# A change to a kernel

A Trainium2 kernel in raw Bass. Each change is traced through the code before it is run; then its result is given, and at the end why.

## The inputs

The reference program's inputs, by name, type and shape:

~~~text
x: float32 [8, 512, 256]
ctx_1024: float32 [8, 512, 256]
L0_attn_Wq: float32 [256, 512]
L0_attn_Wk: float32 [256, 512]
L0_attn_Wv: float32 [256, 512]
L0_attn_Wo: float32 [512, 256]
L0_ffn_kernel: float32 [256, 256]
L0_ffn_bias: float32 [256]
L0_ffn_a: float32 [256, 16]
L0_ffn_b: float32 [16, 256]
~~~

## The kernel

This version passes the check below. Parts that the changes do not touch are left out, as marked.

~~~python
from contextlib import ExitStack
import concourse.bass as bass
from concourse import mybir
F32 = mybir.dt.float32
F32R = mybir.dt.float32r
BF16 = mybir.dt.bfloat16
ALU = mybir.AluOpType
ACT = mybir.ActivationFunctionType
AX_X = mybir.AxisListType.X
P = 128
MASKED = -1.0e30
EPS = 1e-5
QMAX = 7.0
ROUND = 1.5 * 2.0 ** 23
class Count:
    def __init__(self, turn, per_batch):
        self.turn, self.per_batch, self.total = turn, per_batch, 0
    def up(self, n=1):
        self.total += n
        return self.now()
    def now(self, back=0):
        value = self.total - back
        if self.turn.reg is None:
            return value
        assert value > 0
        return (self.turn.reg - self.turn.first) * self.per_batch + value
# ... lines 27 to 29 left out
    def count(self, per_batch):
        self.counts.append(Count(self, per_batch))
        return self.counts[-1]
    def batches(self, eng, body, n_batch):
        first, after = 3, n_batch - 2
        for i in range(-1, first):
            body(i, i)
        before = [c.total for c in self.counts]
# ... lines 38 to 46 left out
def wait(eng, sem, value):
    if not isinstance(value, int) or value > 0:
        eng.wait_ge(sem, value)
def wait_apart(eng, long_past, *waits):
    for _, value in waits:
        if not isinstance(value, int):
            eng.compute_val(value)
    eng.wait_ge(long_past, 1)
    for sem, value in waits:
        wait(eng, sem, value)
def decoder_layer(nc, x, ctx_in, wq, wk, wv, wo, ffn_w, ffn_bias, ffn_a, ffn_b, out):
    N_BATCH, T, C = x.shape
    W = wq.shape[1]
    NH = 16
    D = W // NH
    HD = C // NH
    G = 4
    NG = NH // G
    NT = T // P
    CC = C // P
    RANK = ffn_a.shape[1]
    SLOTS = 4
    STACK = 3 * D
# ... lines 70 to 76 stand in the diff
    CHUNKS = NH // 4
    COFF = [4 * 4 * HD * (j * (j + 1) // 2) for j in range(CHUNKS + 1)]
    x_t = x.rearrange("b (t p) c -> b p t c", p=P)
    ctx_t = ctx_in.rearrange("b (t p) c -> b p t c", p=P)
    out_t = out.rearrange("b (t p) c -> b p t c", p=P)
    def ok(b):
        return 0 <= b < N_BATCH
    with ExitStack() as ctx:
# ... lines 85 to 90 left out
        stack_q = sb("stack_q", [P, SLOTS, G, T], F32R)
        stack_k = sb("stack_k", [P, SLOTS, G, T], F32R)
# ... lines 93 to 96 left out
        values = sb("values", [P, SLOTS, NT, P])
# ... lines 98 to 100 left out
        w_hi = sb("w_hi", [P, CC, 3 * W], F32R)
        w_lo = sb("w_lo", [P, CC, 3 * W], F32R)
        wo_sb = sb("wo_sb", [P, NG, C])
        seg_max = sb("seg_max", [P, G, NT])
        neg_max = sb("neg_max", [P, 2, G, NT])
        max_row = sb("max_row", [G * NT, 2, P], F32R)
# ... lines 107 to 110 left out
        x1 = sb("x1", [P, NT, C])
        x1n = sb("x1n", [P, NT, C])
        ctx_sb = sb("ctx_sb", [P, NT, C])
        x2 = sb("x2", [P, NT, C])
# ... lines 115 to 118 left out
        wf_hi = sb("wf_hi", [P, CC, C], F32R)
        wf_lo = sb("wf_lo", [P, CC, C], F32R)
# ... lines 121 to 135 left out
        ident = sb("ident", [P, P])
# ... lines 137 to 139 left out
        ones = sb("ones", [P, P])
        minus_half, minus_one, eps = sb("minus_half", [P, NT]), sb("minus_one", [P, NT]), sb("eps", [P, NT])
        head_mask = sb("head_mask", [P, NH, NH], BF16)
        bias_bc = sb("bias_bc", [P, C])
        scal = sb("scal", [P, 8])
        late_scores = x_in[:, 0, :].rearrange("p (q k) -> p q k", k=NH)
        flat = prod[:, :, :].rearrange("p a n -> p (a n)")
        w_raw = flat[:, 0:CC * 3 * W].rearrange("p (c n) -> p c n", c=CC)
        fw_raw = flat[:, CC * 3 * W:CC * 3 * W + CC * C].rearrange("p (c n) -> p c n", c=CC)
        fw_q = flat[:, CC * 3 * W + CC * C:CC * 3 * W + 2 * CC * C].rearrange("p (c n) -> p c n", c=CC)
        a_raw = x2n[:, 0, 0:CC * RANK].rearrange("p (c r) -> p c r", c=CC)
        a_t = x2n[0:RANK, 1, 0:C]
        b_raw = x2n[0:RANK, 2, 0:C]
        bias_row = x2n[0:1, 3, 0:C]
        max_line = x2[0:1, 0, 0:P]
        max_bank = [psum(f"max_bank{n}", [P, T]) for n in range(2)]
        exp_bank = [psum(f"exp_bank{n}", [P, T]) for n in range(2)]
        misc = [psum(f"misc{n}", [P, T]) for n in range(2)]
        acc_bank = psum("acc_bank", [P, T])
        sum_bank = psum("sum_bank", [P, T])
        w_loaded, wo_loaded, small_loaded = sem("w_loaded"), sem("wo_loaded"), sem("small_loaded")
        x_loaded, x1_loaded = sem("x_loaded"), sem("x1_loaded")
        ctx_loaded = [sem(f"ctx_loaded{t}") for t in range(NT)]
        const_ready, ones_ready = sem("const_ready"), sem("ones_ready")
        w_hi_ready, w_lo_ready = sem("w_hi_ready"), sem("w_lo_ready")
        wf_hi_ready, wf_ready = sem("wf_hi_ready"), sem("wf_ready")
        setup_pe, setup_dve, setup_act = sem("setup_pe"), sem("setup_dve"), sem("setup_act")
        ln_stats = [sem(f"ln{n}_stats") for n in range(3)]
        ln_scale = [sem(f"ln{n}_scale") for n in range(3)]
        ln_done = [sem(f"ln{n}_done") for n in range(3)]
# ... lines 170 to 173 left out
        v_psum, v_ready = sem("v_psum"), sem("v_ready")
        stacked, max_stacked = sem("stacked"), sem("max_stacked")
        max_scored, max_taken, max_ready = sem("max_scored"), sem("max_taken"), sem("max_ready")
        max_psum, max_row_ready = sem("max_psum"), sem("max_row_ready")
        exp_scored, exp_done, pv_done = sem("exp_scored"), sem("exp_done"), sem("pv_done")
# ... lines 179 to 188 left out
        x2_ready, x1_kept, yb_ready = sem("x2_ready"), sem("x1_kept"), sem("yb_ready")
# ... lines 190 to 197 left out
        def query_units():
            for h in range(G):
                yield [(h, 3, 0, T)], (3 * P, 1, 0)
            for h in range(G):
                yield [(h, 2, 0, 3 * P), (h, 0, 3 * P, P)], (2 * P, 2, P)
            for h in range(0, G, 2):
                yield [(h, 1, 0, 2 * P), (h + 1, 1, 2 * P, 2 * P)], (P, 2, 2 * P)
        KEY_UNITS, QUERY_UNITS = list(key_units()), list(query_units())
        assert len(KEY_UNITS) == len(QUERY_UNITS) == UNITS
        def stages(i, g):
            def group(ahead):
# ... lines 209 to 218 stand in the diff
        def tiles(i, g):
            def tile(back):
                b, t = divmod(g - back, NT)
                return (b - 1, t) if ok(i + b - 1) else None
# ... lines 223 to 229 left out
        def score_products(engine, t, chunks):
            for j in chunks:
                keys = 4 * (j + 1)
                last = engine.tensor_tensor(
                    qk_prod[:, COFF[j]:COFF[j + 1]].rearrange("p (q k d) -> p q k d", q=4, d=HD),
                    x1n[:, t, 4 * j * HD:4 * (j + 1) * HD].rearrange("p (q o d) -> p q o d", o=1, d=HD)
                    .to_broadcast([P, 4, keys, HD]),
                    ctx_sb[:, t, 0:keys * HD].rearrange("p (o k d) -> p o k d", o=1, d=HD)
# ... lines 238 to 249 stand in the diff
            return w[:, c, 0:2 * W].rearrange("p (n d h) -> p n d h", h=G, d=D)
        def first_rows(w):
            return w[:, 0:2 * NG:NG, :, :]
        def other_rows(w, which):
            return w[:, which * NG + 1:(which + 1) * NG, :, :]
        @block.sync
        def _(sp):
            turn = Turn()
            n_x_used = turn.count(CC)
            n_hi, n_lo = turn.count(2 * NG), turn.count(2 * NG)
            n_free = turn.count(UNITS * NG)
# ... lines 261 to 267 left out
            sp.dma_start(wo_sb[:, :, :], wo.rearrange("(g p) n -> p g n", p=P)).then_inc(wo_loaded, 16)
            sp.dma_start(fw_raw, ffn_w.rearrange("(c p) n -> p c n", p=P)).then_inc(small_loaded, 16)
            sp.dma_start(a_raw, ffn_a.rearrange("(c p) r -> p c r", p=P)).then_inc(small_loaded, 16)
            sp.dma_start(b_raw, ffn_b).then_inc(small_loaded, 16)
            sp.dma_start(bias_row, ffn_bias.rearrange("(o n) -> o n", o=1)).then_inc(small_loaded, 16)
            def body(i, b):
                for g in range(NG):
                    st = stages(i, g)
                    if g == 1 and ok(i + 2):
                        wait_apart(sp, const_ready, (xt_psum, n_x_used.up(CC)))
                        sp.dma_start(x_in[:, :, :], x_t[b + 2]).then_inc(x_loaded, 16)
                    if g == 3 and ok(i - 3):
                        wait_apart(sp, const_ready, (y_ready, n_y.up(CC)))
                        sp.dma_start(out_t[b - 3], y_sb[:, :, :]).then_inc(y_stored, 16)
                        n_stored.up(16)
                    if ok(i - 1):
                        wait_apart(sp, const_ready, (hpv_prod, n_pv.up() - NT))
                        sp.dma_start(ctx_sb[:, g, :], ctx_t[b - 1, :, g, :]).then_inc(ctx_loaded[g], 16)
                    if st["A"]:
                        s = st["A"][1]
                        wait_apart(sp, const_ready, (exp_scored, n_free.up(UNITS) - UNITS * SLOTS))
# ... lines 289 to 291 left out
                        wait_apart(sp, const_ready, (qk_hi_ready, n_hi.up()))
                        stack(stack_q, 0, q_hi)
                        stack(stack_q, 2, q_hi)
                        wait_apart(sp, const_ready, (qk_lo_ready, n_lo.up()))
                        stack(stack_q, 1, q_lo)
                        wait_apart(sp, const_ready, (qk_hi_ready, n_hi.up()))
                        stack(stack_k, 0, k_hi)
                        stack(stack_k, 1, k_hi)
                        wait_apart(sp, const_ready, (qk_lo_ready, n_lo.up()))
                        stack(stack_k, 2, k_lo)
                    if g == 0 and ok(i - 1):
                        if ok(i - 2):
                            wait_apart(sp, const_ready, (x1_kept, n_kept.up()))
                        sp.dma_start(x1[:, :, :], x_t[b - 1]).then_inc(x1_loaded, 16)
            turn.batches(sp, body, N_BATCH)
            sp.wait_ge(y_stored, n_stored.now())
        @block.tensor
        def _(pe):
            turn = Turn()
            n_ln = [turn.count(LN_PARTS), None, turn.count(LN_PARTS)]
# ... lines 312 to 317 stand in the diff
            n_max_bank, n_max_ready = turn.count(UNITS * NG), turn.count(NG)
            n_exp_bank, n_probs, n_v = turn.count(UNITS * NG), turn.count(UNITS * NG), turn.count(NG)
            n_acc, n_attn = turn.count(NG), turn.count(NG)
            def take(bank, reader, count):
                for s, c, total in readers[bank]:
                    wait(pe, s, c.now(c.total - total))
                count.up()
                readers[bank][:] = [(reader, count, count.total)]
                return misc[bank]
            def last_readers():
                readers[0][:] = [(v_ready, r_v, r_v.total)]
                readers[1][:] = [(attn_ready, r_attn, r_attn.total)]
            def mm(*args, **kw):
# ... lines 331 to 358 stand in the diff
                    last = nc.tensor.transpose(bank[:, t * P:(t + 1) * P], src[:, t, c * P:(c + 1) * P], ident[:, :])
                last.then_inc(sem_out, 1)
            def project_qk(g, which):
                bank = take(which, qk_lo_ready, r_lo)
                n = 0
                for c in range(CC):
                    for wpart, xpart in split_terms(w_hi, w_lo, xt_hi, xt_lo):
                        last = mm(bank[:, :], wpart[:, c, which * W + g * P:which * W + (g + 1) * P],
# ... lines 367 to 369 left out
            def project_v(pair, half):
                bank = take(1 - half, v_ready, r_v)
                for t in range(2):
                    tok = (2 * half + t) * P
                    n = 0
                    for c in range(CC):
                        for wpart, xpart in split_terms(w_hi, w_lo, xt_hi, xt_lo):
                            last = mm(bank[:, t * 2 * P:(t + 1) * 2 * P], xpart[:, c, tok:tok + P],
                                      wpart[:, c, 2 * W + pair * 2 * P:2 * W + (pair + 1) * 2 * P],
                                      start=(n == 0), stop=(n == 5))
                            n += 1
                last.then_inc(v_psum, 1)
            def scores(bank, unit, lhs, rhs, slot, rows, key_side, done):
                parts, (col, count, step) = unit
                for n, (h, blk, at, width) in enumerate(parts):
                    first = blk * P if key_side else 0
                    mm(bank[:, at:at + width], lhs[0:rows, slot, h, blk * P:(blk + 1) * P],
                       rhs[0:rows, slot, h, first:first + width], start=(n == 0), stop=False,
                       skip_group_check=True)
                mask = mask_k if key_side else mask_q
                if count == 1:
                    o, m = bank[:, col:col + P], mask[:, :]
                else:
                    o = bank[:, :].rearrange("p (a n) -> p a n", n=P)[:, col // P:col // P + step // P + 1:step // P, :]
                    m = mask[:, None, :].to_broadcast([P, 2, P])
                mm(o, ident_b[:, :], m, start=False, stop=True, skip_group_check=True).then_inc(done, 1)
            def attend(units, slot, first_tile):
# ... lines 397 to 410 left out
                last.then_inc(pv_done, len(units))
            def output_projection(half):
                bank = take(half, x1_added, r_x1)
# ... lines 414 to 419 left out
            def ffn(half):
                bank = take(half, y_ready, r_y)
                for t in range(2):
                    tok = (2 * half + t) * P
                    k = 0
                    for c in range(CC):
                        for xpart, wpart in split_terms(x2t_hi, x2t_lo, wf_hi, wf_lo):
                            last = mm(bank[:, t * C:(t + 1) * C], xpart[:, c, tok:tok + P],
# ... lines 428 to 430 left out
            def body(i, b):
                if 1 <= i < N_BATCH:
                    last_readers()
                for g in range(NG):
                    st = stages(i, g)
                    first_tile = UNITS * g
                    if (i, g) == (-1, 1):
# ... lines 438 to 461 stand in the diff
                        if st["C"]:
                            if n == 3:
                                if g % 2 == 0:
                                    pe.wait_ge(v_ready, n_v.up(2))
                                wait(pe, acc_saved, n_acc.up() - 1)
                            if n in (3, 5, 7, 9):
                                attend((n - 3, n - 2), st["C"][1], first_tile)
                        if g == 1 and ok(i - 1) and n == 0:
                            output_projection(1)
                        if st["A"] and n in (1, 2) and (i, g) != FIRST_PASS:
# ... lines 472 to 497 stand in the diff
                        if g == 0 and ok(i + 1) and n in (7, 8):
                            if n == 7:
                                pe.wait_ge(ln_done[0], n_ln[0].up(LN_PARTS))
                            transpose_tokens(x_in, xt_psum, n - 7, xt_ready, r_xt)
                        if g == 0 and ok(i - 1) and n == 9:
                            pe.wait_ge(attn_ready, n_attn.up(NG))
                            output_projection(0)
                        if g == 1 and ok(i - 3) and n in (7, 8):
                            if n == 7:
                                pe.wait_ge(ln_done[2], n_ln[2].up(LN_PARTS))
                            transpose_tokens(x2n, x2t_psum, n - 7, x2t_ready, r_x2t)
                        if g == 2 and ok(i - 3) and n in (7, 8):
                            if n == 7:
                                pe.wait_ge(x2t_ready, n_x2t.up(CC))
                            ffn(n - 7)
            pe.wait_ge(const_ready, 1)
            turn.batches(pe, body, N_BATCH)
        @block.scalar
        def _(act):
            turn = Turn()
            n_ln = [turn.count(1), turn.count(1), turn.count(1)]
            n_ln2, n_lo = turn.count(LN_PARTS), turn.count(2 * NG)
            n_xt, n_x2t, n_yb = turn.count(CC), turn.count(CC), turn.count(1)
            n_qk, n_staged = turn.count(2 * NG), turn.count(16 * STACK_DMAS * NG)
            n_v, n_values = turn.count(NG), turn.count(UNITS * NG)
            n_row, n_row_free = turn.count(NG), turn.count(16 * NG)
            n_exp, n_saved, n_norm = turn.count(UNITS * NG), turn.count(UNITS * NG), turn.count(NG)
            n_x1n, n_shift = turn.count(NT), turn.count(NT)
            def copy(dst, src):
                return nc.scalar.activation(dst, src, ACT.Identity)
            def layernorm(which, src, dst, part):
# ... lines 529 to 533 left out
                last.then_inc(ln_done[which], 1)
            nc.scalar.preload_act_table_set("natural_log_exp_and_others")
            layernorm(0, x_in, x_in, 0)
            layernorm(0, x_in, x_in, 1)
            act.wait_ge(w_loaded, 48)
# ... lines 539 to 544 stand in the diff
                        last = copy(other_rows(by_row(w_hi, c), which), other_rows(by_head(w_raw, c), which))
                last.then_inc(w_hi_ready, 1)
                copy(w_hi[:, :, 2 * W:], w_raw[:, :, 2 * W:]).then_inc(w_hi_ready, 1)
            def body(i, b):
# ... lines 549 to 555 stand in the diff
                            nc.scalar.activation(probs[:, (UNITS * g + n) % PTR, :], exp_bank[n % 2][:, :],
                                                 ACT.Exp, scale=SCALE).then_inc(exp_done, 1)
                        if attended and n == (0 if late(i, g) else 1):
                            act.wait_ge(h_shifted, n_shift.up())
                            if was_late(i, g):
                                act.wait_ge(hpv_prod, n_shift.now(1))
                            src = late_scores if was_late(i, g) else head_probs[:, :, :]
                            nc.scalar.activation(head_probs[:, :, :], src, ACT.Exp,
                                                 scale=SCALE).then_inc(h_exp, 1)
                        if st["N"] and n == 2:
                            act.wait_ge(pv_done, n_saved.up(UNITS))
# ... lines 567 to 572 stand in the diff
                            if n == 1:
                                wait(act, stacked, n_staged.up(16 * STACK_DMAS) - 16 * STACK_DMAS)
# ... lines 575 to 588 stand in the diff
                                act.wait_ge(qk_lo_ready, n_lo.now())
                            elif (i, g) == (N_BATCH - 1, 1):
                                act.wait_ge(x1_added, CC * (N_BATCH - 1))
                            elif (i, g) == (N_BATCH - 1, 2):
                                act.wait_ge(x2t_ready, CC * (N_BATCH - 3))
                            elif (i, g) == (N_BATCH - 1, 3):
                                act.wait_ge(y_ready, CC * (N_BATCH - 3))
                            else:
                                act.wait_ge(attn_ready, n_norm.now(1))
                            for half in (0, 1):
                                src = log_sum[(1 - half) * 2 * D:(2 - half) * 2 * D, :]
# ... lines 600 to 612 stand in the diff
                            if n == 5:
                                wait(act, hqk_prod, n_x1n.up(NT) - NT)
                            layernorm(1, x1, x1n, n - 5)
                        if g == 0 and ok(i + 1) and n in (7, 8):
                            act.wait_ge(xt_psum, n_xt.up())
                            copy(xt_hi[:, n - 7, :], misc[n - 7][:, :]).then_inc(xt_hi_ready, 1)
# ... lines 619 to 634 stand in the diff
        @block.vector
        def _(dve):
            turn = Turn()
            n_own = turn.count(3 + NT)
            n_x, n_x1 = turn.count(16), turn.count(16)
            n_scale = [turn.count(1), turn.count(1), turn.count(1)]
            n_hi, n_xt, n_x2t = turn.count(2 * NG), turn.count(CC), turn.count(CC)
            n_scored, n_row = turn.count(UNITS * NG), turn.count(NG)
            n_inv = turn.count(NG)
            n_wo, n_y, n_yb = turn.count(CC), turn.count(CC), turn.count(1)
            n_prod, n_masked, n_exp = turn.count(NT), turn.count(NT), turn.count(NT)
            n_pv, n_kept, n_norm = turn.count(NT), turn.count(1), turn.count(NT)
            def own(ins):
                ins.then_inc(dve_own, 1)
                dve.wait_ge(dve_own, n_own.up())
            def f32(ap):
# ... lines 651 to 665 stand in the diff
                vec.tensor_reduce(scal[:, 0:1], fw_flat, axis=AX_X, op=ALU.max,
# ... lines 667 to 689 stand in the diff
                for t in (2 * part, 2 * part + 1):
                    last = vec.bn_stats(ln_raw[:, which, t, :], src[:, t, :])
                if part == 0:
                    return
                last.then_inc(dve_own, 1)
                dve.wait_ge(dve_own, n_own.up())
                vec.tensor_copy(touched[:, which, :], ln_raw[:, which, 0, 0:1])
                for t in range(NT):
                    last = vec.bn_aggr(ln_mv[:, which, t, :], ln_raw[:, which, t, :])
                last.then_inc(ln_stats[which], 1)
            def take_max(n, ring):
                dve.wait_ge(max_scored, n_scored.up())
                bank = max_bank[n % 2]
                if n < G:
                    o, v = neg_max[:, ring, n:n + 1, 3], bank[:, :]
                elif n < 2 * G:
                    o, v = seg_max[:, n - G, :], bank[:, :].rearrange("p (s k) -> p s k", k=P)
                else:
                    h = 2 * (n - 2 * G)
                    o, v = neg_max[:, ring, h:h + 2, 1], bank[:, :].rearrange("p (s k) -> p s k", k=2 * P)
                vec.tensor_reduce(o, v, axis=AX_X, op=ALU.max, negate=True).then_inc(max_taken, 1)
# ... lines 711 to 722 left out
            def tile_inverses(i, g):
                dve.wait_ge(h_exp, n_exp.up())
                own(vec.tensor_reduce(head_sum[:, :], head_probs[:, :, :], axis=AX_X, op=ALU.add))
                wait(dve, hpv_prod, n_norm.up() - 1)
                last = vec.reciprocal(head_inv[:, :], head_sum[:, :])
                if late(i, g):
                    own(last)
                    last = vec.tensor_tensor(head_probs[:, :, :], head_probs[:, :, :],
                                             head_inv[:, :, None].to_broadcast([P, NH, NH]), ALU.mult)
                last.then_inc(h_inv, 1)
            def add_to_x1(half):
                dve.wait_ge(wo_psum, n_wo.up())
                v = x1[:, 2 * half:2 * half + 2, :]
                vec.tensor_tensor(v, v, misc[half][:, :].rearrange("p (t c) -> p t c", c=C),
                                  ALU.add).then_inc(x1_added, 1)
            def body(i, b):
                for g in range(NG):
# ... lines 740 to 752 stand in the diff
                        if g == 1 and ok(i - 1) and n == 0:
                            dve.wait_ge(x1_loaded, n_x1.up(16))
                            add_to_x1(0)
                        if st["A"] and n in (2, 3):
# ... lines 757 to 759 left out
                            vec.tensor_tensor(lo[:, :], misc[which][:, :], f32(hi[:, :]),
                                              ALU.subtract).then_inc(qk_lo_ready, 1)
                        if scored and late(i, g) and n == 0:
                            t = scored[1]
                            dve.wait_ge(ctx_loaded[t], 16 * (b + scored[0] + 1))
                            dve.wait_ge(ln_done[1], LN_PARTS * (b + scored[0] + 1))
                            dve.wait_ge(hqk_sum, n_prod.now())
                            own(score_products(vec, t, LATE_VECTOR))
                        if g == 3 and ok(i - 2) and n in (7, 8):
                            dve.wait_ge(x2_ready, n_pv.now())
# ... lines 770 to 772 left out
                        if added and n == (0 if late(i, g) else 0):
                            dve.wait_ge(hpv_prod, n_pv.up())
                            wait(dve, x2_ready, n_pv.now(1))
# ... lines 776 to 784 left out
                        if g == 1 and ok(i - 1) and n == 1:
                            add_to_x1(1)
                        if g == 1 and ok(i - 1) and n in (1, 2):
                            dve.wait_ge(x1_added, n_wo.now(2 - n))
                            ln_statistics(1, x1, n - 1)
                        if added and not late(i, g) and n == 0:
                            value_sums((2,))
                        if added and not late(i, g) and n == 0:
# ... lines 793 to 799 stand in the diff
                            dve.wait_ge(hpv_sum, n_pv.now())
                            vec.tensor_tensor(x2[:, t, :], x2[:, t, :], head_out[:, :], ALU.add).then_inc(x2_ready, 1)
                        if st["N"] and n == 6:
                            dve.wait_ge(inv_ready, n_inv.up())
                            vec.tensor_tensor(attn_t[:, st["N"][1], :], acc_sb[:, :], misc[1][:, :],
                                              ALU.mult).then_inc(attn_ready, 1)
                        if scored and n == 5:
                            dve.wait_ge(hqk_prod, n_prod.up())
                            wait(dve, h_masked, n_masked.up() - 1)
# ... lines 809 to 813 left out
                        if g == 0 and ok(i + 1) and n in (8, 9):
                            dve.wait_ge(xt_hi_ready, n_xt.up())
                            vec.tensor_tensor(xt_lo[:, n - 8, :], misc[n - 8][:, :], f32(xt_hi[:, n - 8, :]),
                                              ALU.subtract).then_inc(xt_ready, 1)
                        if g == 1 and ok(i - 3) and n in (8, 9):
                            dve.wait_ge(x2t_hi_ready, n_x2t.up())
                            vec.tensor_tensor(x2t_lo[:, n - 8, :], misc[n - 8][:, :], f32(x2t_hi[:, n - 8, :]),
                                              ALU.subtract).then_inc(x2t_ready, 1)
                        if g == 2 and ok(i - 3) and n in (8, 9):
                            half = n - 8
                            if half == 0:
                                dve.wait_ge(yb_ready, n_yb.up())
                            dve.wait_ge(y_psum, n_y.up())
                            v = y_sb[:, 2 * half:2 * half + 2, :]
                            vec.tensor_tensor(v, v, misc[half][:, :].rearrange("p (t c) -> p t c", c=C),
                                              ALU.add).then_inc(y_ready, 1)
                        if scored and n == 9:
                            masked = head_probs[:, :, :]
                            if late(i, g):
                                masked = late_scores
                                dve.wait_ge(hqk_sum, n_prod.now())
                                dve.wait_ge(h_exp, n_exp.now())
                                vec.tensor_tensor(masked, head_scores[:, :, :], head_mask[:, :, :],
                                                  ALU.add).then_inc(h_masked, 1)
                            dve.wait_ge(h_masked, n_masked.now())
                            vec.tensor_reduce(head_max[:, :], masked, axis=AX_X, op=ALU.max).then_inc(h_max, 1)
                            if late(i, g):
# ... lines 841 to 857 stand in the diff
            dve.wait_ge(w_hi_ready, 1)
            for c in range(CC):
                last = vec.tensor_tensor(first_rows(by_row(w_lo, c)), first_rows(by_head(w_raw, c)),
                                         f32(first_rows(by_row(w_hi, c))), ALU.subtract)
            last.then_inc(w_lo_ready, 1)
            turn.batches(dve, body, N_BATCH)
        @block.gpsimd
        def _(pool):
            turn = Turn()
            n_own = turn.count(3 * 2 + NT)
# ... lines 868 to 876 left out
            def own(ins):
                ins.then_inc(pool_own, 1)
                pool.wait_ge(pool_own, n_own.up())
            def ln_coefficients(which):
                pool.wait_ge(ln_stats[which], n_stats[which].up())
                wait(pool, ln_done[which], n_scaled[which].up(LN_PARTS) - LN_PARTS)
# ... lines 883 to 885 left out
                gp.tensor_tensor(ln_bias[:, which, :], ln_negm[:, which, :], ln_rstd[:, which, :],
                                 ALU.mult).then_inc(ln_scale[which], 1)
# ... lines 888 to 909 left out
            def body(i, b):
                for g in range(NG):
                    scored, attended, added = tiles(i, g)
# ... lines 913 to 967 left out
def kernel(**inputs):
# ... lines 969 to 973 left out
    for name in INPUTS:
        a = np.ascontiguousarray(inputs[name])
        arrays[f"in_{name}"] = a
        args.append(nc.dram_tensor(f"in_{name}", a.shape, mybir.dt.from_np(a.dtype), kind="ExternalInput").ap())
# ... lines 978 to 982 left out
~~~

## The check

Each version is built for the chip and then run in the instruction-level simulator with its race detector on. The run must end, and the outputs must be finite and agree with the reference within bounds. A version can fail by a data race, a semaphore race, a deadlock, NaN or inf, wrong values, a read of memory that it has not written, or a refusal by the build. The simulator fills memory that was never written with NaN and refuses most reads of bytes that still belong to an earlier tile.

## Change 1, to the kernel above

~~~diff
--- before.py
+++ after.py
@@ -70,7 +70,6 @@
     SCALE = float(HD) ** -0.5
     assert D * G == P and D == 32 and NG == 4 and NT == 4 and CC == 2 and HD == 16 and T == 512
     UNITS = 10
-    SHIFT = 1
     LN_PARTS = 2
     STACK_DMAS = 6
     PTR = 4
@@ -209,10 +208,6 @@
                 b, n = divmod(g + ahead, NG)
                 return (b, n) if ok(i + b) else None
             return {"C": group(0), "B": group(2), "A": group(3), "M": group(1), "N": group(-1)}
-        def max_unit(i, g, n):
-            st = stages(i, g)
-            group, unit = (st["B"], n - SHIFT) if n >= SHIFT else (st["M"], n + UNITS - SHIFT)
-            return (group[1], unit) if group else None
         def values_pair(i, g):
             b, n = divmod(g + 2, NG)
             return (b, n // 2) if g % 2 == 0 and ok(i + b) else None
@@ -238,12 +233,6 @@
                     .to_broadcast([P, 4, keys, HD]), ALU.mult)
             return last
         FIRST_PASS = (-1, 2)
-        def qk_unit(i, g):
-            return 0 if (i, g) == FIRST_PASS else 1
-        def row_unit(i, g):
-            return 0 if (i, g) == (-1, 3) else 3
-        def first_value_unit(i, g):
-            return 3 if (i, g) == FIRST_PASS else 0
         def by_head(w, c):
             return w[:, c, 0:2 * W].rearrange("p (n h d) -> p n d h", h=G, d=D)
         def by_row(w, c):
@@ -312,6 +301,7 @@
             r_lo, r_v, r_row, r_xt = turn.count(2 * NG), turn.count(NG), turn.count(NG), turn.count(CC)
             r_attn, r_x1 = turn.count(NG), turn.count(CC)
             r_x2t, r_y = turn.count(CC), turn.count(CC)
+            r_setup = turn.count(0)
             readers = [[], []]
             n_xt, n_x2t = turn.count(CC), turn.count(CC)
             n_stack, n_row = turn.count(16 * STACK_DMAS * NG), turn.count(16 * NG)
@@ -331,28 +321,32 @@
                 return nc.tensor.matmul(*args, **kw)
             def split_terms(a_hi, a_lo, b_hi, b_lo):
                 return ((a_hi, b_hi), (a_hi, b_lo), (a_lo, b_hi))
+            def take_for_setup(bank, *waits):
+                for s, c, total in readers[bank]:
+                    wait(pe, s, c.now(c.total - total))
+                readers[bank][:] = [(s, r_setup, value) for s, value in waits]
+                return misc[bank]
             def ffn_largest():
+                bank = take_for_setup(0, (setup_dve, 2), (setup_act, 1))
                 pe.wait_ge(setup_dve, 1)
-                nc.tensor.transpose(acc_bank[0:1, 0:P], scal[:, 0:1], ident[:, :]).then_inc(setup_pe, 1)
+                nc.tensor.transpose(bank[0:1, 0:P], scal[:, 0:1], ident[:, :]).then_inc(setup_pe, 1)
+                pe.wait_ge(small_loaded, 64)
                 for c in range(CC):
-                    last = nc.tensor.transpose(sum_bank[0:RANK, c * P:(c + 1) * P], a_raw[:, c, :], ident[:, :])
+                    last = nc.tensor.transpose(bank[0:RANK, (c + 1) * P:(c + 2) * P], a_raw[:, c, :], ident[:, :])
                 last.then_inc(setup_pe, 1)
             def ffn_scale():
+                bank = take_for_setup(0, (setup_dve, 3))
                 pe.wait_ge(setup_dve, 2)
-                mm(acc_bank[:, 0:1], ones[0:1, 0:P], scal[0:1, 1:2], start=True, stop=True).then_inc(setup_pe, 1)
+                mm(bank[:, 0:1], ones[0:1, 0:P], scal[0:1, 1:2], start=True, stop=True).then_inc(setup_pe, 1)
+            def ffn_bias_rows():
+                bank = take_for_setup(1, (setup_act, 2))
+                mm(bank[:, 0:C], ones[0:1, 0:P], bias_row, start=True, stop=True).then_inc(setup_pe, 1)
             def ffn_low_rank():
+                bank = take_for_setup(1, (wf_hi_ready, 1))
                 pe.wait_ge(setup_act, 1)
                 for c in range(CC):
-                    last = mm(sum_bank[:, c * C:(c + 1) * C], a_t[:, c * P:(c + 1) * P], b_raw, start=True, stop=True)
+                    last = mm(bank[:, c * C:(c + 1) * C], a_t[:, c * P:(c + 1) * P], b_raw, start=True, stop=True)
                 last.then_inc(setup_pe, 1)
-            def ffn_bias_rows():
-                pe.wait_ge(setup_dve, 3)
-                mm(acc_bank[:, 0:C], ones[0:1, 0:P], bias_row, start=True, stop=True).then_inc(setup_pe, 1)
-            def ffn_weights_done():
-                pe.wait_ge(setup_act, 2)
-                pe.wait_ge(wf_ready, 1)
-                pe.wait_ge(wo_loaded, 16)
-                pe.wait_ge(ones_ready, 1)
             def transpose_tokens(src, sem_out, c, reader, count):
                 bank = take(c, reader, count)
                 for t in range(NT):
@@ -438,24 +432,34 @@
                         pe.wait_ge(w_lo_ready, 1)
                     if (i, g) == FIRST_PASS:
                         pe.wait_ge(w_lo_ready, 2)
+                        for half in (0, 1):
+                            project_v(values_pair(i, g)[1], half)
+                        pe.wait_ge(w_lo_ready, 3)
                         for which in (0, 1):
                             project_qk(st["A"][1], which)
                     if (i, g) == (0, 0):
-                        ffn_weights_done()
+                        pe.wait_ge(ones_ready, 1)
+                    if (i, g) == (1, 0):
+                        pe.wait_ge(wf_ready, 1)
+                        pe.wait_ge(wo_loaded, 16)
                     if st["C"]:
                         pe.wait_ge(max_stacked, n_row.up(16))
                     for n in range(UNITS):
+                        if st["M"] and n == 1:
+                            pe.wait_ge(max_ready, n_max_ready.up())
+                            bank = take(0, max_row_ready, r_row)
+                            nc.tensor.transpose(bank[0:G * NT, 0:P],
+                                                neg_max[:, st["M"][1] % 2, :, :].rearrange("p h t -> p (h t)"),
+                                                ident[:, :]).then_inc(max_psum, 1)
                         if st["C"]:
                             wait(pe, exp_done, n_exp_bank.up() - 2)
                             scores(exp_bank[n % 2], KEY_UNITS[n], stack_k, stack_q, st["C"][1], STACK + 1,
                                    True, exp_scored)
-                        taken = max_unit(i, g, n)
-                        if taken:
-                            slot, unit = taken
-                            if unit == 0:
+                        if st["B"]:
+                            if n == 0:
                                 pe.wait_ge(stacked, n_stack.up(16 * STACK_DMAS))
                             wait(pe, max_taken, n_max_bank.up() - 2)
-                            scores(max_bank[unit % 2], QUERY_UNITS[unit], stack_q, stack_k, slot, STACK,
+                            scores(max_bank[n % 2], QUERY_UNITS[n], stack_q, stack_k, st["B"][1], STACK,
                                    False, max_scored)
                         if st["N"] and n == 1:
                             attend((8, 9), st["N"][1], first_tile - UNITS)
@@ -472,26 +476,16 @@
                             if n == 1 and st["A"][1] == 0:
                                 pe.wait_ge(xt_ready, n_xt.up(CC))
                             project_qk(st["A"][1], n - 1)
-                        if st["M"] and n == row_unit(i, g):
-                            pe.wait_ge(max_ready, n_max_ready.up())
-                            bank = take(0, max_row_ready, r_row)
-                            nc.tensor.transpose(bank[0:G * NT, 0:P],
-                                                neg_max[:, st["M"][1] % 2, :, :].rearrange("p h t -> p (h t)"),
-                                                ident[:, :]).then_inc(max_psum, 1)
-                        if values_pair(i, g) and n in (first_value_unit(i, g), 5):
-                            if (i, g) == FIRST_PASS:
-                                pe.wait_ge(w_lo_ready, 3)
+                        if values_pair(i, g) and n in (0, 5) and (i, g) != FIRST_PASS:
                             project_v(values_pair(i, g)[1], n // 5)
-                        if (i, g) == FIRST_PASS:
-                            if n == 5:
-                                pe.wait_ge(small_loaded, 64)
-                                ffn_largest()
-                            if n == 7:
-                                ffn_scale()
-                            if n == 8:
-                                ffn_low_rank()
-                            if n == 9:
-                                ffn_bias_rows()
+                        if (i, g) == (0, 1) and n == 7:
+                            ffn_largest()
+                        if (i, g) == (0, 2) and n == 7:
+                            ffn_scale()
+                        if (i, g) == (0, 2) and n == 8:
+                            ffn_bias_rows()
+                        if (i, g) == (0, 3) and n == 7:
+                            ffn_low_rank()
                         if st["N"] and n == 4:
                             r_attn.up()
                             readers[1][:] = [(attn_ready, r_attn, r_attn.total)]
@@ -539,6 +533,12 @@
             for c in range(CC):
                 last = copy(first_rows(by_row(w_hi, c)), first_rows(by_head(w_raw, c)))
             last.then_inc(w_hi_ready, 1)
+            def keep_values(pair, half):
+                act.wait_ge(v_psum, n_v.up())
+                if half == 0:
+                    wait(act, pv_done, n_values.up(2 * UNITS) - UNITS * SLOTS)
+                copy(values[:, 2 * pair:2 * pair + 2, 2 * half:2 * half + 2, :],
+                     misc[1 - half][:, :].rearrange("p (t s n) -> p s t n", t=2, s=2)).then_inc(v_ready, 1)
             def other_weights():
                 for which in (0, 1):
                     for c in range(CC):
@@ -549,7 +549,18 @@
                 for g in range(NG):
                     st = stages(i, g)
                     scored, attended, added = tiles(i, g)
+                    if (i, g) == FIRST_PASS:
+                        for half in (0, 1):
+                            keep_values(values_pair(i, g)[1], half)
                     for n in range(UNITS):
+                        if st["M"] and n == 1:
+                            m_slot = st["M"][1]
+                            act.wait_ge(max_psum, n_row.up())
+                            wait(act, max_stacked, n_row_free.up(16) - 32)
+                            copy(max_row[:, m_slot % 2, :], misc[0][0:G * NT, 0:P]).then_inc(max_row_ready, 1)
+                            wait_apart(act, const_ready, (max_row_ready, n_row.now()))
+                            nc.scalar.dma_start(stack_q[STACK:STACK + 1, m_slot, :, :].bitcast(F32),
+                                                max_row[:, m_slot % 2, :].bitcast(F32)).then_inc(max_stacked, 16)
                         if st["C"]:
                             act.wait_ge(exp_scored, n_exp.up())
                             wait(act, pv_done, n_exp.now(PTR) if turn.reg is not None or n_exp.total > PTR else 0)
@@ -567,6 +578,8 @@
                             wait(act, attn_ready, n_norm.up() - 1)
                             copy(acc_sb[:, :], acc_bank[:, :])
                             nc.scalar.activation(log_sum[:, :], sum_bank[:, :], ACT.Ln).then_inc(acc_saved, 1)
+                        if values_pair(i, g) and n == 1 and (i, g) != FIRST_PASS:
+                            keep_values(values_pair(i, g)[1], 0)
                         if st["A"] and n in (1, 2):
                             act.wait_ge(qk_psum, n_qk.up())
                             n_lo.up()
@@ -575,14 +588,10 @@
                             copy((q_hi, k_hi)[n - 1][:, :], misc[n - 1][:, :]).then_inc(qk_hi_ready, 1)
                         if g == 0 and ok(i - 3) and n in (2, 2 + 1):
                             layernorm(2, x2, x2n, n - 2)
-                        if st["M"] and n == row_unit(i, g):
-                            m_slot = st["M"][1]
-                            act.wait_ge(max_psum, n_row.up())
-                            wait(act, max_stacked, n_row_free.up(16) - 32)
-                            copy(max_row[:, m_slot % 2, :], misc[0][0:G * NT, 0:P]).then_inc(max_row_ready, 1)
-                            wait_apart(act, const_ready, (max_row_ready, n_row.now()))
-                            nc.scalar.dma_start(stack_q[STACK:STACK + 1, m_slot, :, :].bitcast(F32),
-                                                max_row[:, m_slot % 2, :].bitcast(F32)).then_inc(max_stacked, 16)
+                        if g == 0 and ok(i - 2) and n == 3:
+                            wait(act, yb_ready, n_yb.up() - 1)
+                            wait(act, ln_done[2], n_ln2.up(LN_PARTS) - LN_PARTS)
+                            copy(x2[:, :, :], x1[:, :, :]).then_inc(x1_kept, 1)
                         if st["N"] and n == 4:
                             act.wait_ge(acc_saved, n_norm.now())
                             if st["A"]:
@@ -600,13 +609,8 @@
                                 last = nc.scalar.activation(misc[1][half * 2 * D:(half + 1) * 2 * D, :], src, ACT.Exp,
                                                             scale=-1.0)
                             last.then_inc(inv_ready, 1)
-                        if values_pair(i, g) and n in (first_value_unit(i, g) + 1, 5):
-                            act.wait_ge(v_psum, n_v.up())
-                            if n != 5:
-                                wait(act, pv_done, n_values.up(2 * UNITS) - UNITS * SLOTS)
-                            slot, half = 2 * values_pair(i, g)[1], n // 5
-                            copy(values[:, slot:slot + 2, 2 * half:2 * half + 2, :],
-                                 misc[1 - half][:, :].rearrange("p (t s n) -> p s t n", t=2, s=2)).then_inc(v_ready, 1)
+                        if values_pair(i, g) and n == 5 and (i, g) != FIRST_PASS:
+                            keep_values(values_pair(i, g)[1], 1)
                         if g == 3 and ok(i + 2) and n in (5, 5 + 1):
                             layernorm(0, x_in, x_in, n - 5)
                         if g == 1 and ok(i - 1) and n in (5, 6):
@@ -619,16 +623,12 @@
                         if g == 1 and ok(i - 3) and n in (7, 8):
                             act.wait_ge(x2t_psum, n_x2t.up())
                             copy(x2t_hi[:, n - 7, :], misc[n - 7][:, :]).then_inc(x2t_hi_ready, 1)
-                        if g == 0 and ok(i - 2) and n == 4:
-                            wait(act, yb_ready, n_yb.up() - 1)
-                            wait(act, ln_done[2], n_ln2.up(LN_PARTS) - LN_PARTS)
-                            copy(x2[:, :, :], x1[:, :, :]).then_inc(x1_kept, 1)
-                        if (i, g) == FIRST_PASS and n == 6:
+                        if (i, g) == (0, 1) and n == 8:
                             act.wait_ge(setup_pe, 2)
-                            copy(a_t, sum_bank[0:RANK, 0:C]).then_inc(setup_act, 1)
-                        if (i, g) == FIRST_PASS and n == 9:
-                            act.wait_ge(setup_pe, 5)
-                            copy(bias_bc[:, :], acc_bank[:, 0:C]).then_inc(setup_act, 1)
+                            copy(a_t, misc[0][0:RANK, P:P + C]).then_inc(setup_act, 1)
+                        if (i, g) == (0, 2) and n == 9:
+                            act.wait_ge(setup_pe, 4)
+                            copy(bias_bc[:, :], misc[1][:, 0:C]).then_inc(setup_act, 1)
                     if (i, g) == (-1, 0):
                         other_weights()
             turn.batches(act, body, N_BATCH)
@@ -651,15 +651,14 @@
                 return ap.bitcast(F32)
             vec = nc.vector
             def other_weights():
-                dve.wait_ge(w_hi_ready, 2)
+                dve.wait_ge(w_hi_ready, 3)
+                vec.tensor_tensor(w_lo[:, :, 2 * W:], w_raw[:, :, 2 * W:], f32(w_hi[:, :, 2 * W:]),
+                                  ALU.subtract).then_inc(w_lo_ready, 1)
                 for which in (0, 1):
                     for c in range(CC):
                         last = vec.tensor_tensor(other_rows(by_row(w_lo, c), which), other_rows(by_head(w_raw, c), which),
                                                  f32(other_rows(by_row(w_hi, c), which)), ALU.subtract)
                 last.then_inc(w_lo_ready, 1)
-                dve.wait_ge(w_hi_ready, 3)
-                vec.tensor_tensor(w_lo[:, :, 2 * W:], w_raw[:, :, 2 * W:], f32(w_hi[:, :, 2 * W:]),
-                                  ALU.subtract).then_inc(w_lo_ready, 1)
             def ffn_largest():
                 dve.wait_ge(small_loaded, 64)
                 fw_flat = fw_raw.rearrange("p c n -> p (c n)")
@@ -667,23 +666,30 @@
                                   apply_absolute_value=True).then_inc(setup_dve, 1)
             def ffn_scale():
                 dve.wait_ge(setup_pe, 1)
-                vec.tensor_reduce(scal[0:1, 1:2], acc_bank[0:1, 0:P], axis=AX_X, op=ALU.max).then_inc(setup_dve, 1)
+                vec.tensor_reduce(scal[0:1, 1:2], misc[0][0:1, 0:P], axis=AX_X, op=ALU.max).then_inc(setup_dve, 1)
             def ffn_inverse():
                 dve.wait_ge(setup_pe, 3)
-                own(vec.tensor_scalar(scal[:, 2:3], acc_bank[:, 0:1], 1.0 / QMAX, None, ALU.mult))
+                own(vec.tensor_scalar(scal[:, 2:3], misc[0][:, 0:1], 1.0 / QMAX, None, ALU.mult))
                 vec.reciprocal(scal[:, 3:4], scal[:, 2:3]).then_inc(setup_dve, 1)
-            def ffn_weights():
-                dve.wait_ge(setup_dve, 3)
-                own(vec.tensor_scalar(fw_q, fw_raw, scal[:, 3:4], None, ALU.mult))
-                own(vec.tensor_scalar(fw_q, fw_q, ROUND, None, ALU.add))
-                own(vec.tensor_scalar(fw_q, fw_q, -ROUND, None, ALU.add))
-                own(vec.tensor_scalar(fw_q, fw_q, -QMAX - 1.0, QMAX, ALU.max, ALU.min))
-                own(vec.tensor_scalar(fw_q, fw_q, scal[:, 2:3], None, ALU.mult))
-                dve.wait_ge(setup_pe, 4)
-                own(vec.tensor_tensor(fw_q, fw_q, sum_bank[:, :].rearrange("p (c n) -> p c n", c=CC), ALU.add))
-                vec.tensor_copy(wf_hi[:, :, :], fw_q).then_inc(wf_hi_ready, 1)
-                dve.wait_ge(wf_hi_ready, 1)
-                vec.tensor_tensor(wf_lo[:, :, :], fw_q, f32(wf_hi[:, :, :]), ALU.subtract).then_inc(wf_ready, 1)
+            def ffn_weights(n):
+                if n == 1:
+                    dve.wait_ge(setup_dve, 3)
+                    own(vec.tensor_scalar(fw_q, fw_raw, scal[:, 3:4], None, ALU.mult))
+                if n == 2:
+                    own(vec.tensor_scalar(fw_q, fw_q, ROUND, None, ALU.add))
+                if n == 3:
+                    own(vec.tensor_scalar(fw_q, fw_q, -ROUND, None, ALU.add))
+                if n == 4:
+                    own(vec.tensor_scalar(fw_q, fw_q, -QMAX - 1.0, QMAX, ALU.max, ALU.min))
+                if n == 5:
+                    own(vec.tensor_scalar(fw_q, fw_q, scal[:, 2:3], None, ALU.mult))
+                if n == 8:
+                    dve.wait_ge(setup_pe, 5)
+                    own(vec.tensor_tensor(fw_q, fw_q, misc[1][:, :].rearrange("p (c n) -> p c n", c=CC), ALU.add))
+                    vec.tensor_copy(wf_hi[:, :, :], fw_q).then_inc(wf_hi_ready, 1)
+                if n == 9:
+                    dve.wait_ge(wf_hi_ready, 1)
+                    vec.tensor_tensor(wf_lo[:, :, :], fw_q, f32(wf_hi[:, :, :]), ALU.subtract).then_inc(wf_ready, 1)
             def ln_statistics(which, src, part):
                 if part == 0:
                     wait(dve, ln_scale[which], n_scale[which].up() - 1)
@@ -740,13 +746,12 @@
                     st = stages(i, g)
                     scored, attended, added = tiles(i, g)
                     for n in range(UNITS):
-                        taken = max_unit(i, g, n)
-                        if taken:
-                            ring, unit = taken[0] % 2, taken[1]
-                            if unit == 0:
+                        if st["B"]:
+                            ring = st["B"][1] % 2
+                            if n == 0:
                                 wait(dve, max_psum, n_row.up() - 2)
-                            take_max(unit, ring)
-                            if unit == UNITS - 1:
+                            take_max(n, ring)
+                            if n == UNITS - 1:
                                 dve.wait_ge(max_taken, n_scored.now())
                                 vec.tensor_reduce(neg_max[:, ring, :, 2], seg_max[:, :, 0:3], axis=AX_X, op=ALU.min)
                                 vec.tensor_copy(neg_max[:, ring, :, 0], seg_max[:, :, 3]).then_inc(max_ready, 1)
@@ -793,7 +798,7 @@
                             value_sums((0, 1)).then_inc(hpv_sum, 1)
                         if attended and not late(i, g) and n == 2:
                             tile_inverses(i, g)
-                        if added and n == 4:
+                        if added and n == (6 if g == 0 else 4):
                             t = added[1]
                             if t == 0:
                                 dve.wait_ge(x1_kept, n_kept.up())
@@ -841,17 +846,16 @@
                                 dve.wait_ge(h_max, n_masked.now())
                                 vec.tensor_tensor(masked, masked, head_max[:, :, None].to_broadcast([P, NH, NH]),
                                                   ALU.subtract).then_inc(h_shifted, 1)
-                        if (i, g) == FIRST_PASS:
-                            if n == 5:
-                                ffn_scale()
-                            if n == 7:
-                                ffn_inverse()
-                        if (i, g) == (-1, 3) and n == 0:
-                            ffn_weights()
-                    if (i, g) == (-1, 0):
+                        if (i, g) == (0, 1) and n == 0:
+                            ffn_largest()
+                        if (i, g) == (0, 1) and n == 8:
+                            ffn_scale()
+                        if (i, g) == (0, 2) and n == 8:
+                            ffn_inverse()
+                        if (i, g) == (0, 3):
+                            ffn_weights(n)
+                    if (i, g) == (-1, 1):
                         other_weights()
-                    if (i, g) == (-1, 1):
-                        ffn_largest()
             dve.wait_ge(x_loaded, n_x.up(16))
             ln_statistics(0, x_in, 0)
             ln_statistics(0, x_in, 1)
~~~

### Trace

**Step 1. Hunks in order.**
- `SHIFT`, `max_unit`, `qk_unit`, `row_unit` and `first_value_unit` go.
- PE gains `r_setup = turn.count(0)` and `take_for_setup`. FFN setup leaves `acc_bank`/`sum_bank` for `misc[0]`/`misc[1]`, and `ffn_weights_done` goes.
- PE projects V before QK in `FIRST_PASS`. `wf_ready` and `wo_loaded` are waited at (1,0). The max transpose sits at n == 1, query scores use unit n, and setup runs at (0,1) to (0,3).
- ACT gains `keep_values`; the max row moves to n == 1, the `x1_kept` copy to n == 3, and the setup copies to (0,1) and (0,2).
- DVE makes the V part of `w_lo` first, after (-1,1). Setup reads `misc`, `ffn_weights(n)` is spread over (0,3), and the x2 add is at n == 6 for g == 0.

**Step 2. Weights and the first pass.** ACT runs `other_weights()` after (-1,0), so `w_hi_ready` reaches 3. DVE finishes the group 0 `lo` reads in (-1,1), then raises `w_lo_ready` to 2 (V) and 3 (other rows). PE at (-1,2) waits 2, projects V half 0 into bank 1 and half 1 into bank 0, then waits 3. `project_qk` takes bank 0 after `v_ready` 2 and bank 1 after `v_ready` 1. ACT calls `keep_values` before its n loop, so both counts come. DVE needs nothing from PE's (-1,2) first. No cycle, and each weight is written before use.

**Step 3. Unshifted max units.** B at pass g runs units 0 to 9, and DVE posts `max_ready` at n == 9. M at the next pass waits for it at n == 1. First trip: B at (-1,2), M at (-1,3), C at (0,0), whose `max_stacked` wait is 16. The ring guard is `wait(dve, max_psum, n_row.up() - 2)`: the third B waits for the first transpose. ACT copies the row at n == 1 before its exp, and PE issues the transpose before that score, so the orders agree.

**Step 4. Does `last_readers` still name enough?** At i = 1 it claims `v_ready` for bank 0 and `attn_ready` for bank 1. The true last user of bank 0 in (0,3) is now `project_qk` at n == 1, since the row transpose precedes it. PE at (1,0) takes bank 0 for the transpose at n == 1. At n == 0 it waited `stacked` for the group projected in (0,3); SP stacked that group only after both `qk_lo_ready` counts. The same chain holds on later trips. Bank 1's true last user at (0,3) is `ffn_low_rank`, reader `wf_hi_ready`; the override drops it, but `pe.wait_ge(wf_ready, 1)` at (1,0) comes first, and `wf_ready` follows the read.

**Step 5. Count of zero.** `c.now(c.total - total)` gives 0 - (0 - value) = value while `reg` is None. Entries live only in i = 0 and are replaced by `last_readers` at i = 1, so no loop trip sees them.

**Step 6. Setup at (0,1).** DVE at n == 0 posts `setup_dve` 1. PE at n == 7 takes bank 0 after `qk_lo_ready`, writes columns 0:128 of partition 0, posts `setup_pe` 1, then writes columns 128:384 and posts 2. DVE `ffn_scale` at n == 8 waits only for 1: can it read the bank while PE still writes it? The lines before it are `take_max(8)`, which waits for the score PE issues at n == 8, after all three transposes. The Trainium skill's TensorE page says matmuls complete in program order, so all writes are over.

**Step 7. The two readers of that bank.** ACT at n == 8 waits `setup_pe` 2 and copies `misc[0][0:RANK, P:P + C]`; DVE reduces `misc[0][0:1, 0:P]`. Nothing orders the two reads. They share bank and quadrant, but not bytes, and neither writes the bank. The Trainium skill's PSUM page says that reads by ScalarE and VectorE of one bank and quadrant collide on silicon. Whether the check's detector counts a pair of reads is not shown; as a byte race there is none, since neither access is a write. This stays open as a possible bank conflict. The next writer waits for both, through `(setup_dve, 2), (setup_act, 1)`.

**Step 8. Setup at (0,2) and (0,3).** `ffn_scale` takes bank 0 at n == 7 after V half 1 (n == 5) and posts 3; `ffn_bias_rows` takes bank 1 at n == 8 after `attn_ready` and posts 4. DVE waits 3, ACT waits 4: issue order matches. At (0,3) `project_qk(…, 1)` takes bank 1 after `setup_act` 2, so the bias copy is done. Low rank at n == 7 waits `attn_ready` from DVE n == 6 and posts 5; DVE waits 5 at n == 8. `take_for_setup` for `ffn_scale` lists `setup_dve` 3, and (1,0) lies after it through `wf_ready`. Each single matmul starts its own group, and later starts clear bits, not data. Offsets 128 to 384 fit 512 columns.

**Step 9. Aliased staging.** `a_raw`, `a_t`, `b_raw` and `bias_row` lie in `x2n`, first rewritten by `layernorm(2, …)` at i = 3. `fw_raw` and `fw_q` lie in `prod`, now needed until (0,3). Head tiles start at batch 0 with i = 1 and need x1, whose first add follows PE's `wf_ready` wait at (1,0). The Pool lines are left out, so its first use of `prod` is not seen. `wo_sb` is first used at (1,0) n == 9, after its wait.

**Step 10. The x2 move.** At (3,0), ACT does `layernorm(2, …)` at n == 2 and 3, then the copy in the same unit, after `ln_done[2]` ≥ 2 and `yb_ready` ≥ 1. So x2 is not overwritten before those readers. `yb_ready` comes from an unseen line, apparently Pool; no printed line makes it need ACT's n == 4. DVE waits `x1_kept` at n == 6, later than the copy. Tile 3 still finishes at (i,3) n == 4, before the statistics at n == 7.

**Step 11. V halves.** At (0,2) `keep_values` waits `pv_done` 60 - 40 = 20 at ACT n == 1. PE issues `attend((8, 9), …)` for that count in its n == 1, after waits for `max_ready`, bank 0, exponentials and `max_taken`, all for work of the last pass. No cycle; steady trips repeat this.

**Step 12. Weighing.** No certain fault was found. The riskiest new access is DVE's read of `misc[0]` after `setup_pe` 1, closed by the `max_scored` wait in `take_max(8)`. The unordered ACT and DVE reads of that bank are the one open doubt, and would show as a bank conflict. Unseen Pool lines are the lesser doubt. The forecast is a pass.

Verdict before the run: it passes the check (chance of passing: 68 in 100).

### Result

The version failed with a data race.

~~~text
PsumBankConflict: PSUM bank conflict (core 0): DVE READ(misc0) and the earlier Activation READ(misc0) both use PSUM bank 4, partitions 0-31, and nothing orders them: the earlier instruction is Activation instruction #63 and engine DVE is only synchronized with Activation instructions through #60.
Prior Instruction I-4821 : ACT Activation wait:S[setup_pe]>=2 out=[dt.float32@x2n_set+256:[[1024, 16], [1, 256]]] in=[dt.float32@misc0_set+128:[[512, 16], [1, 256]], 0, 1, 0] func=ActivationFunctionType.Identity  update:S[setup_act]++1
Current Instruction I-6472 : DVE TensorReduce wait:S[setup_pe]>=1 out=[dt.float32@scal_set+1:[[8, 1], [1, 1]]] in=[dt.float32@misc0_set:[[512, 1], [1, 128]]] op=AluOpType.max axis=AxisListType.X  update:S[setup_dve]++1
~~~

## Trying a fix

Step 7 left this pair open: I-4821 is ACT's `a_t` copy after `setup_pe` 2, I-6472 DVE's `ffn_scale` reduction after `setup_pe` 1. DVE's knowledge of Activation ends at #60; the copy is #63. DVE must also wait for `setup_act` 1.

~~~diff
--- before.py
+++ after.py
@@ -667,4 +667,5 @@
             def ffn_scale():
                 dve.wait_ge(setup_pe, 1)
+                dve.wait_ge(setup_act, 1)
                 vec.tensor_reduce(scal[0:1, 1:2], misc[0][0:1, 0:P], axis=AX_X, op=ALU.max).then_inc(setup_dve, 1)
             def ffn_inverse():
~~~

ACT's copy posts `setup_act` 1, so the reduction follows it. Before that copy ACT needs exponentials and transposes of (0,1), none waiting for DVE's reduction; PE asks for `setup_dve` 2 only in (0,2), so no cycle appears. The later increment to 2 comes from ACT after the counted one. No total changes. A fault in left-out Pool lines, hidden so far, remains the main risk. Chance of passing: 83 in 100.

The patched version passed the check.

The pass confirms that ordering DVE's read after ACT's copy was enough; the patched version was not run on a chip. The patch cures the fault with a wait that was really missing, and gives up an overlap of two reads that had to stay apart. It leaves `dve.wait_ge(setup_pe, 1)` redundant, because ACT waits for 2 first. A wait for `setup_dve` 2 in ACT, before its copy, would order the pair the other way.

## Why change 1 failed

The rule that decides is on the Trainium skill's PSUM page: two engines on one bank and quadrant must be ordered, reads included, even at disjoint columns.

Before the change the maximum line lay in `acc_bank` and the turned `a_raw` in `sum_bank`, so the two readers never met in one bank.

A chip could be harmed: that page measured ScalarE-read against VectorE-read raising `PSUM_COLLISION` with wrong data when they overlap. Whether these two overlap in time was not run.

The trace in hindsight. Step 7 found the pair, the bank and the quadrant, and even that ScalarE and VectorE reads collide, then left it open: "Whether the check's detector counts a pair of reads is not shown; as a byte race there is none". Step 12 carried that doubt into a forecast of a pass.

The forecast leaned on the check needing shared bytes or a writer. Step 7 already had the rule and found nothing that orders the two reads; that was enough to forecast a failure.

Step 12's choice of riskiest access looked at PE against DVE instead of ACT against DVE. Step 7's remark that the next writer waits for both readers is correct, but it orders PE after them, not the readers with each other. Step 6's order of the transposes before the score of n == 8 recounts correctly.

To carry over. When a change gathers results from separate PSUM banks into one, list every engine's reads and writes of that bank and demand that any two from different engines on the same quadrant are ordered, by a wait or a chain of waits, even if both only read and their columns are disjoint.
